# A change to a kernel

A Trainium2 kernel in raw Bass. Each change is traced through the code before it is run; then its result is given, and at the end why.

## The inputs

From the reference program:

~~~python
kernel_name = 'mk_decoder_postln_d1_seqx_r4_565eb8'
~~~

The reference program's inputs, by name, type and shape:

~~~text
x: float32 [8, 512, 256]
ctx_1024: float32 [8, 512, 256]
L0_attn_Wq: float32 [256, 256]
L0_attn_bq: float32 [256]
L0_attn_Wk: float32 [256, 64]
L0_attn_bk: float32 [64]
L0_attn_Wv: float32 [256, 64]
L0_attn_bv: float32 [64]
L0_attn_Wo: float32 [256, 256]
L0_attn_bo: float32 [256]
L0_xattn_W_Q: float32 [16, 256, 64]
L0_xattn_W_K: float32 [16, 256, 64]
L0_xattn_W_V: float32 [16, 256, 64]
L0_xattn_W_O: float32 [16, 64, 256]
L0_xattn_b_Q: float32 [16, 64]
L0_xattn_b_K: float32 [16, 64]
L0_xattn_b_V: float32 [16, 64]
L0_xattn_b_O: float32 [256]
L0_ffn_gate_w: float32 [256, 64]
L0_ffn_shared_gate_w: float32 [256, 1]
L0_ffn_shared_gate_up_w: float32 [256, 1024]
L0_ffn_shared_down_w: float32 [512, 256]
L0_ffn_expert_gate_up_w: float32 [64, 256, 256]
L0_ffn_expert_down_w: float32 [64, 128, 256]
~~~

## The kernel

This version passes the check below. Parts that the changes do not touch are left out, as marked.

~~~python
from contextlib import ExitStack
import concourse.bass as bass
from concourse import mybir
F32 = mybir.dt.float32
F32R = mybir.dt.float32r
BF16 = mybir.dt.bfloat16
U32 = mybir.dt.uint32
ALU = mybir.AluOpType
ACT = mybir.ActivationFunctionType
AX_X = mybir.AxisListType.X
P = 128
B, SEQ, D = 8, 512, 256
TOK = B * SEQ
NT = SEQ // P
DC = D // P
H = 16
UNITS = H // 2
HD1, KV1 = 16, 4
HD2 = 64
STEPS = UNITS * NT
E, TOPK, CAP = 64, 8, 128
FS = 512
FI = 128
ROW = D + E
# ... lines 25 to 31 left out
TURNS = E // EU
def self_attention_timeline():
    pairs = [(g, i) for g in range(KV1) for i in range(2 * NT)]
# ... lines 35 to 42 stand in the diff
        if x + AHEAD < len(pairs):
            order.append(("M", pairs[x + AHEAD]))
            if pairs[x + AHEAD][1] == 2 * NT - 1:
                later.append((x + 2, ("NT", pairs[x + AHEAD][0])))
        order.append(("X", (g, i)))
        for due in [d for d in later if d[0] <= x]:
            order.append(due[1])
            later.remove(due)
        if i % 2 == 1:
# ... lines 52 to 58 stand in the diff
    for n in range(STEPS + 3):
        score = [("S2", n)] if n < STEPS else []
        transposes = [("T2", n - 2)] if 0 <= n - 2 < STEPS else []
# ... lines 62 to 68 stand in the diff
        if n < STEPS and n % 2 == 0:
            order.append(("pick", n // 2))
# ... lines 71 to 83 stand in the diff
        "SM": ["sm"], "RS": ["rs"],
        "o1": ["o1"], "x1T": ["x1T"], "Q2": ["q2"], "K2": ["k2"], "PV2": ["PV2"], "o2": ["o2"], "x2T": ["x2T"],
        "gate": ["gate"], "keys": ["keys"], "down": ["down"]}
# ... lines 87 to 92 stand in the diff
            g_index[use, n] = len(g_index)
    NG = len(g_index)
    assert NG % 2 == 0
    s_index = {}
    for kind, n in order:
# ... lines 98 to 103 stand in the diff
            return stack.enter_context(nc.sbuf_tensor(name, shape, dt))
        def psum(name, shape, dt=F32):
            return stack.enter_context(nc.psum_tensor(name, shape, dt))
        def sem(name):
            return stack.enter_context(nc.semaphore(name))
        q_parts = nc.dram_tensor("q_parts", (2, H * HD1, SEQ), F32).ap()
# ... lines 110 to 118 left out
        wq1 = sb("wq1", [P, DC, H * HD1])
        wk1 = sb("wk1", [P, DC, KV1 * HD1])
        wv1 = sb("wv1", [P, DC, KV1 * HD1])
        wo1 = sb("wo1", [P, KV1, D])
        wq2 = sb("wq2", [P, DC, H * HD2])
        wk2 = sb("wk2", [P, DC, H * HD2])
        wv2 = sb("wv2", [P, DC, H * HD2])
        wo2 = sb("wo2", [P, UNITS, D])
        gw = sb("gw", [P, DC, E + 1])
        supw = sb("supw", [P, DC, 2 * FS])
        sdownw = sb("sdownw", [P, FS // P, D])
        bq1c = sb("bq1c", [P, DC])
        bk1c = sb("bk1c", [KV1 * HD1, 1])
        bv1r = sb("bv1r", [P, KV1 * HD1])
        bqc = sb("bqc", [P, UNITS])
        bkc = sb("bkc", [P, UNITS])
        bvc = sb("bvc", [P, UNITS])
        bo1r = sb("bo1r", [P, D])
        bo2r = sb("bo2r", [P, D])
# ... lines 138 to 140 left out
        xs = sb("xs", [P, NT, D])
        cs = sb("cs", [P, NT, D])
        xT = sb("xT", [P, DC, SEQ])
        cT = sb("cT", [P, DC, SEQ])
        x1s = sb("x1s", [P, NT, D])
        x2s = sb("x2s", [P, NT, ROW])
        parts = sb("parts", [P, 2, 2, SEQ], F32R)
        k1parts = sb("k1parts", [KV1 * HD1, 2, SEQ], F32R)
        q1st = sb("q1st", [P, 4, SEQ], F32R)
        k1st = sb("k1st", [P, KV1, SEQ], F32R)
        k2z = sb("k2z", [P, 2, 2, 2, SEQ], F32R)
        q_slots = [q1st[:, :, :], parts[:, :, :, :].rearrange("p a b n -> p (a b) n"),
                   k2z[:, 0, :, :, :].rearrange("p a b n -> p (a b) n")]
        KQ = 4 * HD1 + 1
        v1s = sb("v1s", [P, NT, KV1, 32])
        v2s = sb("v2s", [P, NT, H * HD2])
        negmax1 = sb("negmax1", [P, 2, 4, NT])
        negrow = sb("negrow", [4 * NT, P], F32R)
# ... lines 159 to 161 left out
        pT = sb("pT", [P, 2, 2, NT, SEQ])
# ... lines 163 to 177 left out
        keyv = probs[:, 1, 1, 0:NT * E].rearrange("p (t h e) -> p t h e", t=2, h=2)
        top8 = sb("top8", [P, NT, TOPK])
        gtmp = sb("gtmp", [P, NT, 4])
# ... lines 181 to 189 stand in the diff
        idx = sb("idx", [P, E], U32)
# ... lines 191 to 198 left out
        yo = xT[:, :, :].rearrange("p c (b n) -> p (c b) n", b=2)
        fin = [xs[:], x1s[:]]
# ... lines 201 to 207 stand in the diff
        consts = sem("consts")
        id_zero = sem("id_zero")
        ones_done = sem("ones_done")
        wprep = sem("wprep")
        g_ready = sem("g_ready")
        g_done = [sem("g_done0"), sem("g_done1")]
        hi_done = sem("hi_done")
        base1 = sem("base1")
        base2 = sem("base2")
        parts_out = sem("parts_out")
        kparts_out = sem("kparts_out")
        k1_in = sem("k1_in")
        q1_in = [sem(f"q1_in{i}") for i in range(3)]
        nm_in = [sem(f"nm_in{i}") for i in range(3)]
# ... lines 222 to 233 left out
        res_done = sem("res_done")
# ... lines 235 to 249 left out
        batch_out = sem("batch_out")
# ... lines 251 to 267 left out
        e_yo = sem("e_yo")
# ... lines 269 to 280 stand in the diff
            return g_done[g_index[use, n] % 2]
        def s_written(eng, b, kind, n):
            eng.wait_ge(s_ready, b * NS + s_index[kind, n] + 1)
        def s_landed(eng, b, *steps):
            need = {}
# ... lines 286 to 288 left out
            for k, count in sorted(need.items()):
                eng.wait_ge(s_done[k], 1 + b * (NS // 2) + count)
# ... lines 291 to 294 left out
        def alone(eng):
# ... lines 296 to 301 stand in the diff
        def turn(eng, copy, b, n):
            u, qt = n // NT, n % NT
            nk = qt + 1
            eng.wait_ge(t_ready, step_no(b, n) + 1)
            if u >= 2:
                g_written(eng, b, "PV2", u - 2)
            copy(pT[:, u % 2, :, 0:nk, qt * P:(qt + 1) * P],
                 T[:, :, 0:nk * P].rearrange("p j (k n) -> p j k n", k=nk)).then_inc(pt_ready, 1)
# ... lines 310 to 380 stand in the diff
                    if not first_turn:
                        sp.wait_ge(e_down, n + 1 - EU)
# ... lines 383 to 388 stand in the diff
                sp.dma_start(both[:, half * CAP:(half + 1) * CAP], found[half * E:(half + 1) * E, :]).then_inc(moved, 16)
            with sp.Fori(1, TURNS) as r:
                weights(r)
            for s in range(EU):
                sp.wait_ge(y_add[s], 16 * TURNS)
# ... lines 394 to 413 left out
        def _(pool):
# ... lines 415 to 430 left out
            nc.gpsimd.iota(token_key[:], pattern=[[-P, NT]], base=TOK, channel_multiplier=-1,
                           allow_small_or_imprecise_dtypes=True).then_inc(consts, 1)
            nc.gpsimd.iota(slot_no[:], pattern=[[0, 1]], base=0, channel_multiplier=1,
                           allow_small_or_imprecise_dtypes=True).then_inc(consts, 1)
            pool.wait_ge(id_zero, 2)
            nc.gpsimd.affine_select(out=ident[:], in_=ident[:], compare_op=ALU.not_equal, fill=1.0, base=0,
                                    pattern=[[-1, P]], channel_multiplier=1).then_inc(consts, 1)
            nc.gpsimd.affine_select(out=maskb[:], in_=maskb[:], compare_op=ALU.is_ge, fill=MASKED, base=0,
# ... lines 439 to 455 stand in the diff
                nc.gpsimd.tensor_scalar(varps[:], mv[:, :, 1], EPS, None, ALU.add).then_inc(ve_done, 1)
                pool.wait_ge(ve_done, k + 1)
                nc.gpsimd.tensor_tensor(rstd[:], varps[:], minus_half[:], ALU.pow).then_inc(rs_done, 1)
            with pool.Fori(0, B) as b:
                for kind, n in order:
                    if kind == "ln1":
                        inverse_deviation(2 * b)
# ... lines 463 to 471 stand in the diff
                                                ALU.add).then_inc(base2, 1)
                    elif kind == "keys":
                        pool.wait_ge(keyv_done, 1 + b + 1)
                        pool.dma_start(table[bass.ds(b * SEQ, SEQ), :].rearrange("(t p) n -> p t n", p=P), x2s[:]).then_inc(table_out, 16)
# ... lines 476 to 505 left out
            with pool.Fori(0, B) as b:
                inverse_deviation(2 * B + b)
        @block.tensor
# ... lines 509 to 523 stand in the diff
                for t in range(NT):
                    i = nc.tensor.transpose(dst[:, t * P:(t + 1) * P], src[:, t, c * P:(c + 1) * P], ident[:])
                i.then_inc(g_ready, 1)
            def product(dst, lhs, rhs):
                n = len(lhs)
                for i, (a, m) in enumerate(zip(lhs, rhs)):
                    last = nc.tensor.matmul(dst, a, m, start=(i == 0), stop=(i == n - 1))
                return last
            def scores(b, kind, n):
# ... lines 533 to 561 stand in the diff
                        if n == (0, 0):
                            pe.wait_ge(k1_in, 64 * (b + 1))
                        if i == 0:
                            pe.wait_ge(q1_in[g % 3], 80 * (b * (2 if g % 3 == 0 else 1) + g // 3 + 1))
# ... lines 566 to 584 left out
                    elif kind == "PV1":
                        g, kt = n
# ... lines 587 to 594 stand in the diff
                        if kt == NT - 1:
                            at.then_inc(z_ready, 1)
                    elif kind == "SM":
                        pe.wait_ge(z_copied, b * KV1 + n + 1)
# ... lines 599 to 602 left out
                    elif kind == "RS":
# ... lines 604 to 608 left out
                        at.then_inc(g_ready, 1)
# ... lines 610 to 615 stand in the diff
                            dst = bank(b, "o2", n, *(("PV2", u) for u in range(UNITS)))
# ... lines 617 to 620 left out
                        i.then_inc(g_ready, 1)
                    elif kind == "x1T":
# ... lines 623 to 632 stand in the diff
                        w = (qt + 1) * P
                        if qt == 0:
                            g_landed(pe, b, "q2", u)
# ... lines 636 to 639 left out
                        for j in range(2):
                            dst = bank2[:, j, 0:w]
                            hi = parts[:, u % 2, 0, qt * P:(qt + 1) * P]
# ... lines 643 to 656 left out
                    elif kind == "PV2":
# ... lines 658 to 665 left out
                        i.then_inc(g_ready, 1)
                    elif kind == "x2T":
# ... lines 668 to 673 stand in the diff
                                        [gw[:, c, :] for c in range(DC)])
                        i.then_inc(g_ready, 1)
# ... lines 676 to 734 left out
        def _(a):
            def evac(b, use, n, dst, bias=None):
                g_written(a, b, use, n)
                if bias is None:
                    nc.scalar.copy(dst, g_bank(use, n)).then_inc(g_sem(use, n), 1)
                else:
                    nc.scalar.activation(dst, g_bank(use, n), ACT.Identity, bias=bias).then_inc(g_sem(use, n), 1)
            def softmax(b, n):
# ... lines 743 to 746 left out
                for j in range(2):
# ... lines 748 to 773 stand in the diff
                        nc.scalar.activation(parts[:, n % 2, 0, :], g_bank("q2", n), ACT.Identity, bias=bqc[:, n:n + 1]).then_inc(hi_done, 1)
                    elif kind == "K2":
                        g_written(a, b, "k2", n)
# ... lines 777 to 779 left out
                        i.then_inc(hi_done, 1)
                    elif kind == "NT":
                        g_written(a, b, "nt", n)
                        if n >= 1:
                            a.wait_ge(nm_in[(n - 1) % 3], 16 * (b * (2 if (n - 1) % 3 == 0 else 1) + (n - 1) // 3 + 1))
                        nc.scalar.copy(negrow[:], g_bank("nt", n)[0:4 * NT, 0:P]).then_inc(g_sem("nt", n), 1)
# ... lines 786 to 791 stand in the diff
                        nc.scalar.copy(zT[:, n, :], T[:, n % 2, :]).then_inc(z_copied, 1)
# ... lines 793 to 798 left out
                    elif kind == "gate":
                        a.wait_ge(gmax_done, b + 1)
                        for t in range(NT):
                            nc.scalar.activation(gexp[:, t, :], g_bank("gate", 0)[:, t * (E + 1):t * (E + 1) + E], ACT.Exp,
                                                 bias=gneg[:, t:t + 1], accum_out=gsum[:, t:t + 1])
# ... lines 804 to 818 left out
            def experts(r, first_turn=False):
                for s in range(EU):
# ... lines 821 to 823 left out
                    nc.scalar.copy(xgT[:, s % PU, :], S[:, s % PU // 2, s % 2, 0:D]).then_inc(e_trs, 1)
# ... lines 825 to 827 left out
            with a.Fori(1, TURNS) as r:
                experts(r)
# ... lines 830 to 839 stand in the diff
                nc.vector.tensor_reduce(negmax[:, n % 4, :], s_slot("S2", n)[:, :, 0:w], AX_X, ALU.max, negate=True).then_inc(nm_ready, 1)
            def divide(b, n):
# ... lines 842 to 844 left out
                v.wait_ge(rr_ready, step_no(b, n) + 1)
# ... lines 846 to 859 stand in the diff
                                            ALU.subtract, ALU.mult).then_inc(ln_done, 1)
            def search(src, dst, r, at):
# ... lines 862 to 864 left out
                nc.vector.max(dst[:, 8 * r:8 * r + 8], src).then_inc(pick, 1)
                v.wait_ge(pick, at + 2 * r + 1)
                alone(v)
                nc.vector.match_replace(src, dst[:, 8 * r:8 * r + 8], src, 0.0).then_inc(pick, 1)
            nc.vector.memset(q1st[:].bitcast(F32), 0.0).then_inc(ones_done, 1)
            nc.vector.memset(parts[:].bitcast(F32), 0.0).then_inc(ones_done, 1)
            nc.vector.memset(k1st[KQ - 1:, :, :].bitcast(F32), 0.0).then_inc(ones_done, 1)
# ... lines 872 to 892 stand in the diff
                            nc.vector.tensor_copy(v2s[:, n // 2, 512:1024], g_bank("V2", n)).then_inc(g_sem("V2", n), 1)
# ... lines 894 to 905 stand in the diff
                            v.wait_ge(kept, 1 + b)
# ... lines 907 to 932 left out
                    elif kind in ("o1", "o2"):
                        tile = x1s if kind == "o1" else x2s
                        if n == 0:
                            v.wait_ge(*((base1, 1 + b + 1) if kind == "o1" else (base2, b + 1)))
                        g_written(v, b, kind, n)
                        dst = tile[:, 2 * n:2 * n + 2, 0:D]
# ... lines 939 to 948 stand in the diff
                        nc.vector.tensor_reduce(gneg[:], logits, AX_X, ALU.max, negate=True).then_inc(gmax_done, 1)
                        g_landed(v, b, "gate", 0)
# ... lines 951 to 1045 left out
            with v.Fori(0, B // 2) as k:
                for half in range(2):
                    v.wait_ge(f_in[half], 32 * (k + 1))
                    for t in range(2):
# ... lines 1050 to 1056 stand in the diff
        "L0_ffn_shared_gate_up_w", "L0_ffn_shared_down_w", "L0_ffn_expert_gate_up_w", "L0_ffn_expert_down_w"]
def kernel(**inputs):
# ... lines 1059 to 1064 left out
    for name in _INS:
        a = _np.ascontiguousarray(inputs[name])
        arrays[f"in_{name}_dram"] = a
        args.append(nc.dram_tensor(f"in_{name}_dram", a.shape, _mybir.dt.from_np(a.dtype), kind="ExternalInput").ap())
# ... lines 1069 to 1072 left out
~~~

## The check

Each version is built for the chip and then run in the instruction-level simulator with its race detector on. The run must end, and the outputs must be finite and agree with the reference within bounds. A version can fail by a data race, a semaphore race, a deadlock, NaN or inf, wrong values, a read of memory that it has not written, or a refusal by the build. The simulator fills memory that was never written with NaN and refuses most reads of bytes that still belong to an earlier tile. The race detector takes semaphore waits and drains, with what follows from them, as order. Queue order serves between TensorE's matmuls and transposes, except in the row-tile case below; on another engine it does not order a compute instruction's write after an earlier compute instruction's read, whatever the distance. It also counts as data races, when nothing orders them, two engines on one PSUM bank and 32-partition quadrant, reads included; two matmuls from different row tiles of one tiling mode into one bank and quadrant; and two Pool instructions in which different Q7 cores both read or both write the same 16 partitions, the cores being counted from each operand's start partition. A wait on an engine's compute instruction covers its earlier compute instructions. Most reads of SBUF or PSUM bytes last written under another tensor's name are refused, padding included.

## Change 1, to the kernel above

~~~diff
--- before.py
+++ after.py
@@ -35,8 +35,8 @@
     order, later = [], []
     for m in range(AHEAD):
         order.append(("M", pairs[m]))
-        if m % 3 == 0:
-            order.append(("V2", 1 + m // 3))
+        if m % 3 == 1:
+            order.append(("V2", m // 3))
         if m == 2 * NT:
             order.append(("NT", 0))
     for x, (g, i) in enumerate(pairs):
@@ -52,7 +52,7 @@
             later.append((x + 1, ("PV1", (g, i // 2))))
         if i == 2 * NT - 1:
             later += [(x + 2, ("E1", g)), (x + 3, ("SM", g)), (x + 5, ("RS", g))]
-    order += [("PV1", (KV1 - 1, NT - 1)), ("E1", KV1 - 1), ("V2", 5), ("SM", KV1 - 1), ("V2", 6), ("RS", KV1 - 1)]
+    order += [("PV1", (KV1 - 1, NT - 1)), ("E1", KV1 - 1), ("V2", 4), ("SM", KV1 - 1), ("V2", 5), ("RS", KV1 - 1)]
     return order
 def cross_attention_timeline(engine):
     order = [("Q2", 0)]
@@ -62,7 +62,7 @@
         division = [("R2", n - 1)] if 0 <= n - 1 < STEPS else []
         order += transposes + score if engine == "scalar" else score + division + transposes
         if n < STEPS and n // NT + 1 < UNITS:
-            if n % NT == 1:
+            if n % NT == 1 and n // NT >= 1:
                 order.append(("K2", n // NT + 1))
             if n % NT == 2:
                 order.append(("Q2", n // NT + 1))
@@ -71,13 +71,18 @@
         if n >= 3 and (n - 3) % NT == NT - 1:
             order.append(("PV2", (n - 3) // NT))
     return order
+def head_timeline():
+    return ([("xT", c) for c in range(DC)] + [("q1", c) for c in range(DC)] + [("k1", 0), ("v1", 0)] +
+            [("cT", c) for c in range(DC)])
 def batch_timeline(engine):
-    t = [("xT", c) for c in range(DC)] + [("q1", c) for c in range(DC)] + [("k1", 0), ("v1", 0)]
-    t += [("cT", c) for c in range(DC)] + [("V2", 0)]
-    t += self_attention_timeline()
-    t += [("o1", i) for i in range(2)] + [("V2", 7), ("K2", 0), ("ln1", 0)] + [("x1T", c) for c in range(DC)]
-    t += cross_attention_timeline(engine)
-    t += [("o2", i) for i in range(2)] + [("ln2", 0)] + [("x2T", c) for c in range(DC)]
+    t = self_attention_timeline()
+    fill = [("V2", 6), ("V2", 7), ("K2", 0), ("K2", 1)]
+    ln1 = [("ln1", 0), ("norm1", 0)]
+    t += [("o1", i) for i in range(2)] + (ln1 + fill if engine == "vector" else fill + ln1)
+    t += [("x1T", c) for c in range(DC)] + cross_attention_timeline(engine)
+    t += [("o2", i) for i in range(2)] + [("ln2", 0)]
+    head = head_timeline()
+    t += head[:3] + [("norm2", 0)] + head[3:] + [("x2T", c) for c in range(DC)]
     t += [("gate", 0), ("up", 0), ("up", 1), ("keys", 0), ("up", 2), ("up", 3)] + [("down", i) for i in range(2)]
     return t
 USES = {"xT": ["xT"], "q1": ["q1"], "k1": ["k1"], "v1": ["v1"], "cT": ["cT"], "V2": ["V2"], "NT": ["nt"],
@@ -87,6 +92,13 @@
 def build(nc, x, ctx, Wq1, bq1, Wk1, bk1, Wv1, bv1, Wo1, bo1, WQ, WK, WV, WO, bQ, bK, bV, bO,
           gate_w, sgate_w, sup_w, sdown_w, eup_w, edown_w, out):
     order = batch_timeline("tensor")
+    head = head_timeline()
+    g_first = {}
+    for kind, n in head:
+        for use in USES[kind]:
+            g_first[use, n] = len(g_first)
+    G0 = len(g_first)
+    assert G0 % 2 == 0
     g_index = {}
     for kind, n in order:
         for use in USES.get(kind, []):
@@ -98,6 +110,9 @@
         if kind in ("M", "X", "S2", "up"):
             s_index[kind, n] = len(s_index)
     NS = len(s_index)
+    HI_PARTS = ("q1", "k1", "K2", "Q2")
+    hi_first = {event: i for i, event in enumerate([event for event in head if event[0] in HI_PARTS])}
+    hi_index = {event: i for i, event in enumerate([event for event in batch_timeline("scalar") if event[0] in HI_PARTS])}
     assert NS % 2 == 0
     with ExitStack() as stack:
         def sb(name, shape, dt=F32):
@@ -181,9 +196,9 @@
         sig = sb("sig", [P, NT])
         keys = sb("keys", [P, CAP + SEQ // 2])
         found = sb("found", [P, CAP])
-        hid = v2s[:, 0:2, :].rearrange("p a (b n) -> p (a b) n", b=2)
-        tnh = v2s[:, 2, :].rearrange("p (s n) -> p s n", s=2)
-        y0s = v2s[:, 3, :].rearrange("p (t n) -> p t n", t=NT)
+        hid = pT[:, 0, 0, :, :]
+        tnh = pT[:, 0, 1, 0:2, :]
+        y0s = pT[:, 0, 1, 2:4, :].rearrange("p a (b n) -> p (a b) n", b=2)
         both = pT[0:E, 0, 1, 1, 0:2 * CAP]
         first = pT[0:E, 0, 1, 2, 0:CAP]
         idxf = pT[:, 0, 1, 3, 0:2 * E].rearrange("p (a e) -> p a e", a=2)
@@ -201,7 +216,10 @@
         fin1 = [cs[:], x2s[:, :, 0:D]]
         zero = sb("zero", [P, SEQ])
         zero_row = zero[0:1, :].rearrange("p (o n) -> p o n", o=1).to_broadcast([1, 4, SEQ])
-        w_in = sem("w_in")
+        w_head = sem("w_head")
+        w_values = sem("w_values")
+        w_cross = sem("w_cross")
+        w_ffn = sem("w_ffn")
         passed = sem("passed")
         x_in = sem("x_in")
         c_in = sem("c_in")
@@ -269,12 +287,18 @@
         y_add = [sem(f"y_add{i}") for i in range(EU)]
         f_in = [sem(f"f_in{i}") for i in range(2)]
         f_out = [sem(f"f_out{i}") for i in range(2)]
-        NW = 26
+        FIRST = None
+        def g_uses(b, use, n):
+            return g_first[use, n] + 1 if b is FIRST else G0 + b * NG + g_index[use, n] + 1
+        def g_done_count(b, k):
+            return 1 + k // 2 + 1 if b is FIRST else 1 + (G0 // 2) + b * (NG // 2) + k // 2 + 1
         def g_written(eng, b, use, n):
-            eng.wait_ge(g_ready, b * NG + g_index[use, n] + 1)
+            eng.wait_ge(g_ready, g_uses(b, use, n))
+        def head_no(b):
+            return 0 if b is FIRST else b + 1
         def g_landed(eng, b, use, n):
-            g = g_index[use, n]
-            eng.wait_ge(g_done[g % 2], 1 + b * (NG // 2) + g // 2 + 1)
+            g = (g_first if b is FIRST else g_index)[use, n]
+            eng.wait_ge(g_done[g % 2], g_done_count(b, g))
         def g_bank(use, n):
             return G[:, g_index[use, n] % 2, :]
         def g_sem(use, n):
@@ -296,6 +320,7 @@
             eng.sem_inc(passed, 1)
         def out_of(s):
             return [T, G][s % PU // 2][:, s % 2, :]
+        W_CROSS = 13
         ROUND_STEPS = 2 * CAP // 8
         def step_no(b, n):
             return b * STEPS + n
@@ -310,71 +335,60 @@
         block = stack.enter_context(nc.Block())
         @block.sync
         def _(sp):
-            loads = [
-                (wq1[:], Wq1.rearrange("(c p) n -> p c n", p=P)),
-                (wk1[:], Wk1.rearrange("(c p) n -> p c n", p=P)),
-                (wv1[:], Wv1.rearrange("(c p) n -> p c n", p=P)),
-                (bq1c[:], bq1.rearrange("(c p) -> p c", p=P)),
-                (bv1r[:], bv1.rearrange("(o n) -> o n", o=1).to_broadcast([P, KV1 * HD1])),
-                (bk1c[:], bk1.rearrange("(p o) -> p o", o=1)),
-                (bo1r[:], bo1.rearrange("(o n) -> o n", o=1).to_broadcast([P, D])),
-                (bo2r[:], bO.rearrange("(o n) -> o n", o=1).to_broadcast([P, D])),
-                (bqc[:], bQ.rearrange("(u j) e -> (j e) u", j=2)),
-                (bkc[:], bK.rearrange("(u j) e -> (j e) u", j=2)),
-                (bvc[:], bV.rearrange("(u j) e -> (j e) u", j=2)),
-                (wo2[:], WO.rearrange("(u j) e d -> (j e) u d", j=2)),
-                (gw[:, :, 0:E], gate_w.rearrange("(c p) n -> p c n", p=P)),
-                (gw[:, :, E:E + 1], sgate_w.rearrange("(c p) n -> p c n", p=P)),
-                (supw[:], sup_w.rearrange("(c p) n -> p c n", p=P)),
-                (sdownw[:], sdown_w.rearrange("(c p) n -> p c n", p=P)),
-            ]
-            for w, src in ((wq2, WQ), (wk2, WK), (wv2, WV)):
-                for c in range(DC):
-                    loads.append((w[:, c, :].rearrange("p (h e) -> p h e", h=H),
-                                  src[:, c * P:(c + 1) * P, :].rearrange("h p e -> p h e")))
-            sp.wait_ge(id_zero, 2)
-            for g in range(4):
-                loads.append((wo1[32 * g:32 * g + HD1, :, :],
-                              Wo1[4 * g * HD1:4 * (g + 1) * HD1, :].rearrange("(kv d) n -> d kv n", kv=KV1)))
-            assert len(loads) == NW, len(loads)
-            for dst, src in loads:
-                sp.dma_start(dst, src, allow_slow_non_contiguous=True).then_inc(w_in, 16)
-            with sp.Fori(0, B) as b:
-                sp.wait_ge(base1, 1 + b)
-                sp.dma_start(xs[:], x[bass.ds(b, 1)].rearrange("o (t p) d -> p (o t) d", p=P)).then_inc(x_in, 16)
-                sp.dma_start(cs[:], ctx[bass.ds(b, 1)].rearrange("o (t p) d -> p (o t) d", p=P)).then_inc(c_in, 16)
+            for dst, src in (
+                    (wq1[:], Wq1.rearrange("(c p) n -> p c n", p=P)),
+                    (bq1c[:], bq1.rearrange("(c p) -> p c", p=P)),
+                    (wk1[:], Wk1.rearrange("(c p) n -> p c n", p=P)),
+                    (bk1c[:], bk1.rearrange("(p o) -> p o", o=1)),
+                    (wv1[:], Wv1.rearrange("(c p) n -> p c n", p=P)),
+                    (bv1r[:], bv1.rearrange("(o n) -> o n", o=1).to_broadcast([P, KV1 * HD1])),
+                    (bo1r[:], bo1.rearrange("(o n) -> o n", o=1).to_broadcast([P, D]))):
+                sp.dma_start(dst, src, allow_slow_non_contiguous=True).then_inc(w_head, 16)
+            def load_inputs(batch):
+                sp.dma_start(xs[:], x[batch].rearrange("o (t p) d -> p (o t) d", p=P)).then_inc(x_in, 16)
+                sp.dma_start(cs[:], ctx[batch].rearrange("o (t p) d -> p (o t) d", p=P)).then_inc(c_in, 16)
+            def load_group(g):
+                dst = q_slots[g % 3]
+                for blk, part in enumerate((0, 1, 0, 1)):
+                    sp.dma_start(dst[blk * HD1:(blk + 1) * HD1, :, :].bitcast(F32),
+                                 q_parts[part, 4 * g * HD1:4 * (g + 1) * HD1, :].rearrange("(h d) n -> d h n", d=HD1)
+                                 ).then_inc(q1_in[g % 3], 16)
+                sp.dma_start(dst[KQ - 1:KQ, :, :].bitcast(F32), zero_row[:, :, :]).then_inc(q1_in[g % 3], 16)
+            def spread_parts(b):
                 for c in range(DC):
                     g_landed(sp, b, "q1", c)
                     for part in range(2):
                         sp.dma_start(q_parts[part, c * P:(c + 1) * P, :], parts[:, c, part, :].bitcast(F32)).then_inc(parts_out, 16)
                 g_landed(sp, b, "k1", 0)
                 sp.dma_start(k_parts.rearrange("s r n -> r s n"), k1parts[:].bitcast(F32)).then_inc(kparts_out, 16)
-                sp.wait_ge(kparts_out, 16 * (b + 1))
+                sp.wait_ge(kparts_out, 16 * (head_no(b) + 1))
                 for blk, part in enumerate((0, 0, 1, 1)):
                     sp.dma_start(k1st[blk * HD1:(blk + 1) * HD1, :, :].bitcast(F32),
                                  k_parts[part].rearrange("(h d) n -> d h n", d=HD1)).then_inc(k1_in, 16)
-                sp.wait_ge(parts_out, 1 + 64 * (b + 1))
-                def load_group(g):
-                    dst = q_slots[g % 3]
-                    for blk, part in enumerate((0, 1, 0, 1)):
-                        sp.dma_start(dst[blk * HD1:(blk + 1) * HD1, :, :].bitcast(F32),
-                                     q_parts[part, 4 * g * HD1:4 * (g + 1) * HD1, :].rearrange("(h d) n -> d h n", d=HD1)
-                                     ).then_inc(q1_in[g % 3], 16)
-                    sp.dma_start(dst[KQ - 1:KQ, :, :].bitcast(F32), zero_row[:, :, :]).then_inc(q1_in[g % 3], 16)
-                def place_maxima(g):
-                    g_landed(sp, b, "nt", g)
-                    sp.dma_start(q_slots[g % 3][KQ - 1:KQ, :, :].bitcast(F32),
-                                 negrow[:].bitcast(F32)).then_inc(nm_in[g % 3], 16)
+                sp.wait_ge(parts_out, 1 + 64 * (head_no(b) + 1))
                 for g in range(3):
                     load_group(g)
-                place_maxima(0)
-                place_maxima(1)
+                g_written(sp, b, "cT", 1)
+                sp.wait_ge(base1, 1 + head_no(b) + 1)
+            def place_maxima(b, g):
+                g_landed(sp, b, "nt", g)
+                sp.dma_start(q_slots[g % 3][KQ - 1:KQ, :, :].bitcast(F32),
+                             negrow[:].bitcast(F32)).then_inc(nm_in[g % 3], 16)
+            load_inputs(slice(0, 1))
+            sp.wait_ge(consts, 14)
+            sp.wait_ge(ones_done, 4)
+            spread_parts(FIRST)
+            with sp.Fori(0, B) as b:
+                load_inputs(bass.ds((b + 1) % B, 1))
+                place_maxima(b, 0)
+                place_maxima(b, 1)
                 s_written(sp, b, "X", (0, 2 * NT - 1))
                 load_group(3)
-                place_maxima(2)
-                place_maxima(3)
+                place_maxima(b, 2)
+                place_maxima(b, 3)
                 s_written(sp, b, "X", (2, 2 * NT - 1))
                 sp.dma_start(q_slots[2][KQ - 1:KQ, :, :].bitcast(F32), zero_row[:, :, :]).then_inc(zero_in, 16)
+                spread_parts(b)
             def weights(r, first_turn=False):
                 for s in range(EU):
                     n = r * EU + s
@@ -383,6 +397,7 @@
                     sp.dma_start(wup[:, s, :, :], eup_w[bass.ds(n, 1)].rearrange("o (c p) n -> p (o c) n", p=P)).then_inc(we_in[s], 16)
                     sp.dma_start(wdn[:, s, :], edown_w[bass.ds(n, 1)].rearrange("o p n -> p (o n)")).then_inc(we_in[s], 16)
             g_landed(sp, B - 1, "down", 1)
+            sp.wait_ge(batch_out, 1 + B)
             weights(0, first_turn=True)
             sp.wait_ge(pick, (B + 1) * ROUND_STEPS)
             for half in range(2):
@@ -439,17 +454,25 @@
                                     pattern=[[-1, P]], channel_multiplier=1).then_inc(consts, 1)
             pool.wait_ge(consts, 13)
             nc.gpsimd.tensor_copy(identb[:], ident[:]).then_inc(consts, 1)
+            pool.wait_ge(w_head, 16 * 7)
+            nc.gpsimd.tensor_scalar(wq1[:], wq1[:], HD1 ** -0.5, None, ALU.mult).then_inc(wprep, 1)
+            nc.gpsimd.tensor_scalar(bq1c[:], bq1c[:], HD1 ** -0.5, None, ALU.mult).then_inc(wprep, 1)
+            def residual1(b):
+                pool.wait_ge(x_in, 16 * (head_no(b) + 1))
+                if b is not FIRST:
+                    g_written(pool, b, "x1T", 1)
+                nc.gpsimd.tensor_tensor(x1s[:], xs[:], bo1r[:].rearrange("p (o n) -> p o n", o=1).to_broadcast([P, NT, D]),
+                                        ALU.add).then_inc(base1, 1)
+            residual1(FIRST)
+            pool.wait_ge(w_cross, 16 * W_CROSS)
+            nc.gpsimd.tensor_scalar(bqc[:], bqc[:], HD2 ** -0.5, None, ALU.mult).then_inc(wprep, 1)
+            nc.gpsimd.tensor_scalar(wq2[:], wq2[:], HD2 ** -0.5, None, ALU.mult).then_inc(wprep, 1)
             for i in range(4):
                 pool.dma_start(sums[1][i * 1024:(i + 1) * 1024, :].rearrange("(a p) n -> p a n", p=P),
                                zero[:, 0:D].rearrange("p (o n) -> p o n", o=1).to_broadcast([P, 8, D])).then_inc(zero_out, 16)
             for i in range(2):
                 pool.dma_start(sums[i][TOK:NROW, :], zero[:, 0:D]).then_inc(zero_out, 16)
             pool.dma_start(table[TOK:NROW, :], zero[:, 0:ROW]).then_inc(zero_out, 16)
-            pool.wait_ge(w_in, 16 * (NW))
-            nc.gpsimd.tensor_scalar(wq1[:], wq1[:], HD1 ** -0.5, None, ALU.mult).then_inc(wprep, 1)
-            nc.gpsimd.tensor_scalar(bq1c[:], bq1c[:], HD1 ** -0.5, None, ALU.mult).then_inc(wprep, 1)
-            nc.gpsimd.tensor_scalar(wq2[:], wq2[:], HD2 ** -0.5, None, ALU.mult).then_inc(wprep, 1)
-            nc.gpsimd.tensor_scalar(bqc[:], bqc[:], HD2 ** -0.5, None, ALU.mult).then_inc(wprep, 1)
             def inverse_deviation(k):
                 pool.wait_ge(ag_done, NT * (k + 1))
                 alone(pool)
@@ -463,9 +486,7 @@
                     elif kind == "ln2":
                         inverse_deviation(2 * b + 1)
                     if kind == "k1":
-                        pool.wait_ge(x_in, 16 * (b + 1))
-                        nc.gpsimd.tensor_tensor(x1s[:], xs[:], bo1r[:].rearrange("p (o n) -> p o n", o=1).to_broadcast([P, NT, D]),
-                                                ALU.add).then_inc(base1, 1)
+                        residual1(b)
                     elif kind == "ln1":
                         pool.wait_ge(ln_done, (2 * b + 1) * NT)
                         nc.gpsimd.tensor_tensor(x2s[:, :, 0:D], x1s[:], bo2r[:].rearrange("p (o n) -> p o n", o=1).to_broadcast([P, NT, D]),
@@ -509,15 +530,16 @@
         def _(pe):
             pe.wait_ge(consts, 14)
             pe.wait_ge(ones_done, 4)
-            pe.wait_ge(wprep, 4)
+            pe.wait_ge(wprep, 2)
             def bank(b, use, n, *results):
-                g = g_index[use, n]
-                need = {g % 2: g // 2}
+                index = g_first if b is FIRST else g_index
+                g = index[use, n]
+                need = {g % 2: g - 2}
                 for r in results:
-                    k = g_index[r]
-                    need[k % 2] = max(need.get(k % 2, 0), k // 2 + 1)
-                for k, count in sorted(need.items()):
-                    pe.wait_ge(g_done[k], 1 + b * (NG // 2) + count)
+                    need[index[r] % 2] = max(need.get(index[r] % 2, -2), index[r])
+                for parity, k in sorted(need.items()):
+                    if b is not FIRST or k >= 0:
+                        pe.wait_ge(g_done[parity], g_done_count(b, k))
                 return G[:, g % 2, :]
             def transposed(b, use, c, src):
                 dst = bank(b, use, c)
@@ -533,29 +555,37 @@
                 k = s_index[kind, n]
                 pe.wait_ge(s_done[k % 2], 1 + b * (NS // 2) + k // 2)
                 return S[:, k % 2, :, :]
+            def head_part(b, kind, n):
+                if kind == "xT":
+                    pe.wait_ge(x_in, 16 * (head_no(b) + 1))
+                    transposed(b, "xT", n, xs)
+                elif kind == "cT":
+                    pe.wait_ge(c_in, 16 * (head_no(b) + 1))
+                    transposed(b, "cT", n, cs)
+                elif kind == "q1":
+                    product(bank(b, "q1", n, ("xT", 0), ("xT", 1)), [wq1[:, c, n * P:(n + 1) * P] for c in range(DC)],
+                            [xT[:, c, :] for c in range(DC)]).then_inc(g_ready, 1)
+                elif kind == "k1":
+                    product(bank(b, "k1", 0)[0:KV1 * HD1, :], [wk1[:, c, :] for c in range(DC)],
+                            [xT[:, c, :] for c in range(DC)]).then_inc(g_ready, 1)
+                elif kind == "v1":
+                    dst = bank(b, "v1", 0)
+                    for t in range(NT):
+                        i = product(dst[:, t * 64:(t + 1) * 64], [xT[:, c, t * P:(t + 1) * P] for c in range(DC)],
+                                    [wv1[:, c, :] for c in range(DC)])
+                    i.then_inc(g_ready, 1)
+            for kind, n in head:
+                head_part(FIRST, kind, n)
+            for c in range(DC):
+                g_landed(pe, FIRST, "cT", c)
             with pe.Fori(0, B) as b:
                 for kind, n in order:
-                    if kind == "xT":
-                        pe.wait_ge(x_in, 16 * (b + 1))
-                        transposed(b, "xT", n, xs)
-                    elif kind == "cT":
-                        pe.wait_ge(c_in, 16 * (b + 1))
-                        transposed(b, "cT", n, cs)
-                    elif kind == "q1":
-                        product(bank(b, "q1", n, ("xT", 0), ("xT", 1)), [wq1[:, c, n * P:(n + 1) * P] for c in range(DC)],
-                                [xT[:, c, :] for c in range(DC)]).then_inc(g_ready, 1)
-                    elif kind == "k1":
-                        product(bank(b, "k1", 0)[0:KV1 * HD1, :], [wk1[:, c, :] for c in range(DC)],
-                                [xT[:, c, :] for c in range(DC)]).then_inc(g_ready, 1)
-                    elif kind == "v1":
-                        dst = bank(b, "v1", 0)
-                        for t in range(NT):
-                            i = product(dst[:, t * 64:(t + 1) * 64], [xT[:, c, t * P:(t + 1) * P] for c in range(DC)],
-                                        [wv1[:, c, :] for c in range(DC)])
-                        i.then_inc(g_ready, 1)
+                    if (kind, n) in head:
+                        head_part(b, kind, n)
                     elif kind == "V2":
                         t, half = n // 2, n % 2
-                        product(bank(b, "V2", n, ("cT", 0), ("cT", 1)), [cT[:, c, t * P:(t + 1) * P] for c in range(DC)],
+                        pe.wait_ge(w_values, 16 * DC) if n == 0 else None
+                        product(bank(b, "V2", n), [cT[:, c, t * P:(t + 1) * P] for c in range(DC)],
                                 [wv2[:, c, half * 512:(half + 1) * 512] for c in range(DC)]).then_inc(g_ready, 1)
                     elif kind == "M":
                         g, i = n
@@ -587,8 +617,6 @@
                         s_landed(pe, b, ("X", (g, 2 * kt)), ("X", (g, 2 * kt + 1)))
                         if kt == 0 and g >= 2:
                             pe.wait_ge(z_copied, b * KV1 + g - 1)
-                        if kt == 0:
-                            g_landed(pe, b, "v1", 0) if g == 0 else None
                         for h in range(4):
                             at = nc.tensor.matmul(T[32 * h:32 * h + 32, g % 2, :], v1s[:, kt, g, :], p1[:, kt, h, :],
                                                   start=(kt == 0), stop=(kt == NT - 1), skip_group_check=True)
@@ -610,6 +638,7 @@
                     elif kind in ("o1", "o2"):
                         w, chunks = (wo1, KV1) if kind == "o1" else (wo2, UNITS)
                         if kind == "o1":
+                            pe.wait_ge(w_cross, 16 * W_CROSS) if n == 0 else None
                             pe.wait_ge(z_divided, KV1 * (b + 1))
                             dst = bank(b, "o1", n)
                         else:
@@ -623,10 +652,12 @@
                         pe.wait_ge(ln_done, (2 * b + 1) * NT)
                         transposed(b, "x1T", n, x1s)
                     elif kind == "Q2":
+                        pe.wait_ge(wprep, 4) if n == 0 else None
                         product(bank(b, "q2", n, ("x1T", 0), ("x1T", 1)), [wq2[:, c, n * P:(n + 1) * P] for c in range(DC)],
                                 [xT[:, c, :] for c in range(DC)]).then_inc(g_ready, 1)
                     elif kind == "K2":
-                        product(bank(b, "k2", n, ("cT", 0), ("cT", 1)), [wk2[:, c, n * P:(n + 1) * P] for c in range(DC)],
+                        pe.wait_ge(w_cross, 16 * W_CROSS) if n == 0 else None
+                        product(bank(b, "k2", n), [wk2[:, c, n * P:(n + 1) * P] for c in range(DC)],
                                 [cT[:, c, :] for c in range(DC)]).then_inc(g_ready, 1)
                     elif kind == "S2":
                         u, qt = n // NT, n % NT
@@ -668,6 +699,7 @@
                         pe.wait_ge(ln_done, (2 * b + 2) * NT)
                         transposed(b, "x2T", n, x2s)
                     elif kind == "gate":
+                        pe.wait_ge(w_ffn, 16 * 4)
                         dst = bank(b, "gate", 0, ("x2T", 0), ("x2T", 1))
                         for t in range(NT):
                             i = product(dst[:, t * (E + 1):(t + 1) * (E + 1)], [xT[:, c, t * P:(t + 1) * P] for c in range(DC)],
@@ -748,26 +780,56 @@
                     i = nc.scalar.activation(probs[:, n % 2, j, 0:w], s_slot("S2", n)[:, j, 0:w], ACT.Exp, bias=negmax[:, n % 4, j:j + 1],
                                              accum_out=rowsum[:, n % 4, j:j + 1])
                 i.then_inc(s_sem("S2", n), 1)
+            for c in range(DC):
+                a.dma_start(wv2[:, c, :].rearrange("p (h e) -> p h e", h=H),
+                            WV[:, c * P:(c + 1) * P, :].rearrange("h p e -> p h e"), allow_slow_non_contiguous=True).then_inc(w_values, 16)
+            cross_loads = [
+                (bkc[:], bK.rearrange("(u j) e -> (j e) u", j=2)),
+                (bqc[:], bQ.rearrange("(u j) e -> (j e) u", j=2)),
+                (bvc[:], bV.rearrange("(u j) e -> (j e) u", j=2)),
+                (bo2r[:], bO.rearrange("(o n) -> o n", o=1).to_broadcast([P, D])),
+                (wo2[:], WO.rearrange("(u j) e d -> (j e) u d", j=2)),
+            ]
+            for w, src in ((wk2, WK), (wq2, WQ)):
+                for c in range(DC):
+                    cross_loads.append((w[:, c, :].rearrange("p (h e) -> p h e", h=H),
+                                        src[:, c * P:(c + 1) * P, :].rearrange("h p e -> p h e")))
+            a.wait_ge(id_zero, 2)
+            for g in range(4):
+                cross_loads.append((wo1[32 * g:32 * g + HD1, :, :],
+                                    Wo1[4 * g * HD1:4 * (g + 1) * HD1, :].rearrange("(kv d) n -> d kv n", kv=KV1)))
+            assert len(cross_loads) == W_CROSS
+            for dst, src in cross_loads:
+                a.dma_start(dst, src, allow_slow_non_contiguous=True).then_inc(w_cross, 16)
+            for dst, src in ((gw[:, :, 0:E], gate_w), (gw[:, :, E:E + 1], sgate_w), (supw[:], sup_w), (sdownw[:], sdown_w)):
+                a.dma_start(dst, src.rearrange("(c p) n -> p c n", p=P), allow_slow_non_contiguous=True).then_inc(w_ffn, 16)
             a.wait_ge(consts, 14)
             a.wait_ge(ones_done, 4)
-            a.wait_ge(wprep, 4)
+            a.wait_ge(wprep, 2)
+            def head_part(b, kind, n):
+                if kind == "xT":
+                    evac(b, kind, n, xT[:, n, :])
+                elif kind == "cT":
+                    evac(b, kind, n, cT[:, n, :])
+                elif kind == "q1":
+                    g_written(a, b, "q1", n)
+                    a.wait_ge(parts_out, 1 + 64 * head_no(b))
+                    nc.scalar.activation(parts[:, n, 0, :], g_bank("q1", n), ACT.Identity, bias=bq1c[:, n:n + 1]).then_inc(hi_done, 1)
+                elif kind == "k1":
+                    g_written(a, b, "k1", 0)
+                    nc.scalar.activation(k1parts[:, 0, :], g_bank("k1", 0)[0:64, :], ACT.Identity, bias=bk1c[:]).then_inc(hi_done, 1)
+            for kind, n in head:
+                head_part(FIRST, kind, n)
             with a.Fori(0, B) as b:
                 for kind, n in batch_timeline("scalar"):
-                    if kind in ("xT", "x1T", "x2T"):
+                    if (kind, n) in head:
+                        head_part(b, kind, n)
+                    elif kind in ("x1T", "x2T"):
                         evac(b, kind, n, xT[:, n, :])
-                    elif kind == "cT":
-                        evac(b, kind, n, cT[:, n, :])
-                    elif kind == "q1":
-                        g_written(a, b, "q1", n)
-                        a.wait_ge(parts_out, 1 + 64 * b)
-                        nc.scalar.activation(parts[:, n, 0, :], g_bank("q1", n), ACT.Identity, bias=bq1c[:, n:n + 1]).then_inc(hi_done, 1)
-                    elif kind == "k1":
-                        g_written(a, b, "k1", 0)
-                        nc.scalar.activation(k1parts[:, 0, :], g_bank("k1", 0)[0:64, :], ACT.Identity, bias=bk1c[:]).then_inc(hi_done, 1)
                     elif kind == "V2":
                         if n >= NT or n % 2 == 0:
-                            if n == 6:
-                                a.wait_ge(batch_out, 1 + b)
+                            if n == 0:
+                                a.wait_ge(w_cross, 16 * W_CROSS)
                             evac(b, "V2", n, v2s[:, n // 2, n % 2 * 512:(n % 2 + 1) * 512])
                     elif kind == "Q2":
                         g_written(a, b, "q2", n)
@@ -786,6 +848,8 @@
                     elif kind == "X":
                         g, i = n
                         s_written(a, b, "X", n)
+                        if n == (0, 0):
+                            a.wait_ge(batch_out, 1 + b)
                         nc.scalar.activation(p1[:, i // 2, 2 * (i % 2):2 * (i % 2) + 2, :], s_slot("X", n), ACT.Exp).then_inc(s_sem("X", n), 1)
                     elif kind == "E1":
                         a.wait_ge(z_ready, b * KV1 + n + 1)
@@ -830,10 +894,9 @@
             hidden(TURNS, -1)
         @block.vector
         def _(v):
-            def low_part(b, use, n, dst, src, bias, hi, count):
-                v.wait_ge(hi_done, count)
+            def low_part(b, event, dst, src, bias, hi):
+                v.wait_ge(hi_done, hi_first[event] + 1 if b is FIRST else len(hi_first) + b * len(hi_index) + hi_index[event] + 1)
                 return nc.vector.scalar_tensor_tensor(out=dst, in0=src, scalar=bias, in1=hi.bitcast(F32), op0=ALU.add, op1=ALU.subtract)
-            HI = DC + 1 + 2 * UNITS
             def maxima(b, n):
                 w = (n % NT + 1) * P
                 s_written(v, b, "S2", n)
@@ -846,14 +909,16 @@
                 for j in range(2):
                     i = nc.vector.tensor_scalar(probs[:, n % 2, j, 0:w], probs[:, n % 2, j, 0:w], rrow[:, n % 4, j:j + 1], None, ALU.mult)
                 i.then_inc(pn_ready, 1)
-            def layernorm(k, tile):
-                v.wait_ge(res_done, 2 * (k + 1))
-                for t in range(NT):
+            def statistics(k, tile, half):
+                v.wait_ge(res_done, 2 * k + half + 1)
+                for t in (2 * half, 2 * half + 1):
                     nc.vector.bn_stats(stats[:, t, :], tile[:, t, 0:D]).then_inc(st_done, 1)
+            def aggregate(k):
                 v.wait_ge(st_done, NT * (k + 1))
                 alone(v)
                 for t in range(NT):
                     nc.vector.bn_aggr(mv[:, t, :], stats[:, t, :]).then_inc(ag_done, 1)
+            def normalize(k, tile):
                 v.wait_ge(rs_done, k + 1)
                 for t in range(NT):
                     nc.vector.tensor_scalar(tile[:, t, 0:D], tile[:, t, 0:D], mv[:, t, 0:1], rstd[:, t:t + 1],
@@ -872,21 +937,24 @@
             v.wait_ge(ones_done, 3)
             nc.vector.memset(k1st[KQ - 1:KQ, :, :].bitcast(F32), 1.0).then_inc(ones_done, 1)
             v.wait_ge(consts, 14)
-            v.wait_ge(wprep, 4)
+            v.wait_ge(wprep, 2)
+            def head_part(b, kind, n):
+                if kind == "q1":
+                    low_part(b, ("q1", n), parts[:, n, 1, :], g_bank("q1", n), bq1c[:, n:n + 1], parts[:, n, 0, :]).then_inc(g_sem("q1", n), 1)
+                elif kind == "k1":
+                    low_part(b, ("k1", 0), k1parts[:, 1, :], g_bank("k1", 0)[0:64, :], bk1c[:], k1parts[:, 0, :]).then_inc(g_sem("k1", 0), 1)
+                elif kind == "v1":
+                    g_written(v, b, "v1", 0)
+                    for t in range(NT):
+                        i = nc.vector.tensor_tensor(v1s[:, t, :, 0:HD1], g_bank("v1", 0)[:, t * 64:(t + 1) * 64].rearrange("p (h d) -> p h d", h=KV1),
+                                                    bv1r[:].rearrange("p (h d) -> p h d", h=KV1), ALU.add)
+                    i.then_inc(g_sem("v1", 0), 1)
+            for kind, n in head:
+                head_part(FIRST, kind, n)
             with v.Fori(0, B) as b:
                 for kind, n in batch_timeline("vector"):
-                    if kind == "q1":
-                        low_part(b, "q1", n, parts[:, n, 1, :], g_bank("q1", n), bq1c[:, n:n + 1], parts[:, n, 0, :],
-                                 b * HI + n + 1).then_inc(g_sem("q1", n), 1)
-                    elif kind == "k1":
-                        low_part(b, "k1", 0, k1parts[:, 1, :], g_bank("k1", 0)[0:64, :], bk1c[:], k1parts[:, 0, :],
-                                 b * HI + DC + 1).then_inc(g_sem("k1", 0), 1)
-                    elif kind == "v1":
-                        g_written(v, b, "v1", 0)
-                        for t in range(NT):
-                            i = nc.vector.tensor_tensor(v1s[:, t, :, 0:HD1], g_bank("v1", 0)[:, t * 64:(t + 1) * 64].rearrange("p (h d) -> p h d", h=KV1),
-                                                        bv1r[:].rearrange("p (h d) -> p h d", h=KV1), ALU.add)
-                        i.then_inc(g_sem("v1", 0), 1)
+                    if (kind, n) in head:
+                        head_part(b, kind, n)
                     elif kind == "V2":
                         if n < NT and n % 2 == 1:
                             g_written(v, b, "V2", n)
@@ -894,12 +962,11 @@
                     elif kind == "K2":
                         for j in range(2):
                             r = slice(64 * j, 64 * j + 64)
-                            i = low_part(b, "k2", n, k2z[r, j, n % 2, 1, :], g_bank("k2", n)[r, :], bkc[r, n:n + 1],
-                                         k2z[r, j, n % 2, 0, :], b * HI + DC + 1 + 2 * n + 1)
+                            i = low_part(b, ("K2", n), k2z[r, j, n % 2, 1, :], g_bank("k2", n)[r, :], bkc[r, n:n + 1],
+                                         k2z[r, j, n % 2, 0, :])
                         i.then_inc(g_sem("k2", n), 1)
                     elif kind == "Q2":
-                        low_part(b, "q2", n, parts[:, n % 2, 1, :], g_bank("q2", n), bqc[:, n:n + 1], parts[:, n % 2, 0, :],
-                                 b * HI + DC + 1 + 2 * n + 2).then_inc(g_sem("q2", n), 1)
+                        low_part(b, ("Q2", n), parts[:, n % 2, 1, :], g_bank("q2", n), bqc[:, n:n + 1], parts[:, n % 2, 0, :]).then_inc(g_sem("q2", n), 1)
                     elif kind == "pick":
                         if n == 0:
                             v.wait_ge(keys_in, 1 + b)
@@ -939,10 +1006,11 @@
                         nc.vector.tensor_tensor(dst, g_bank(kind, n).rearrange("p (t n) -> p t n", t=2), dst, ALU.add).then_inc(res_done, 1)
                         v.wait_ge(res_done, 4 * b + (0 if kind == "o1" else 2) + n + 1)
                         v.sem_inc(g_sem(kind, n), 1)
-                    elif kind == "ln1":
-                        layernorm(2 * b, x1s)
-                    elif kind == "ln2":
-                        layernorm(2 * b + 1, x2s)
+                        statistics(2 * b + (kind == "o2"), tile, n)
+                    elif kind in ("ln1", "ln2"):
+                        aggregate(2 * b + (kind == "ln2"))
+                    elif kind in ("norm1", "norm2"):
+                        normalize(2 * b + (kind == "norm2"), x1s if kind == "norm1" else x2s)
                     elif kind == "gate":
                         g_written(v, b, "gate", 0)
                         logits = g_bank("gate", 0)[:, 0:NT * (E + 1)].rearrange("p (t e) -> p t e", t=NT)[:, :, 0:E]
@@ -1050,7 +1118,9 @@
                         part = slice(2 * t, 2 * t + 2)
                         nc.vector.tensor_tensor(fin[half][:, part, :], fin[half][:, part, :], fin1[half][:, part, :],
                                                 ALU.add).then_inc(res_done, 1)
-                    layernorm(2 * B + 2 * k + half, fin[half])
+                        statistics(2 * B + 2 * k + half, fin[half], t)
+                    aggregate(2 * B + 2 * k + half)
+                    normalize(2 * B + 2 * k + half, fin[half])
 _INS = ["x", "ctx_1024", "L0_attn_Wq", "L0_attn_bq", "L0_attn_Wk", "L0_attn_bk", "L0_attn_Wv", "L0_attn_bv",
         "L0_attn_Wo", "L0_attn_bo", "L0_xattn_W_Q", "L0_xattn_W_K", "L0_xattn_W_V", "L0_xattn_W_O",
         "L0_xattn_b_Q", "L0_xattn_b_K", "L0_xattn_b_V", "L0_xattn_b_O", "L0_ffn_gate_w", "L0_ffn_shared_gate_w",
~~~

### Trace

1. The diff, hunk by hunk.
   - V2 steps are renumbered: 0..3 inside the M lead, 4 and 5 at the end of self attention.
   - `("K2", 1)` leaves the cross timeline.
   - `head_timeline` (xT, q1, k1, v1, cT) runs once before the loop, then at the tail of each batch. V2 6/7 and K2 0/1 become filler around ln1, and norm1/norm2 are split off.
   - `g_first`, `G0`, `hi_first` and `hi_index` are added.
   - `hid`, `tnh` and `y0s` move from `v2s` to `pT`.
   - `w_in` splits into `w_head`, `w_values`, `w_cross`, `w_ffn`.
   - The count helpers take `FIRST`.
   - Sync gets `load_inputs`, `spread_parts` and a `batch_out` wait. Pool gets `residual1`.
   - PE gets new `bank` arithmetic and loses cT and v1 waits.
   - Scalar issues weight DMAs, and its `batch_out` wait moves from V2 6 to X (0,0).
   - Vector splits `layernorm` in three.

2. Does bank parity agree between `g_first` and `g_bank`, which uses `g_index` only? In `g_first`: xT 0,1; q1 2,3; k1 4; v1 5; cT 6,7; G0 = 8. In a batch before the head: V2 8, NT 4, SM 4, RS 4, o1 2, K2 8, x1T 2, Q2 8, PV2 8, o2 2, which is 50 if E1 takes no bank. The head then sits at 50..57, with the same parities. x2T, gate, keys and down make NG = 64, even. This needs V2 3 at m = 10, so AHEAD of at least 11; that line is left out. The old form (`m % 3 == 0` giving V2 1..4) fits 10 to 12. At 10 the assert on NG would trip; nothing printed says 10.

3. `g_done_count` on first trips: FIRST k=0 gives 2; b=0, k=-2 gives 1+4-1+1 = 5, which is the start value 1 plus four FIRST evacuations per parity. b=1, k=-2 gives 5+32 = 37. These are consistent. For FIRST with g < 2 the wait is skipped and the banks are fresh.

4. V2 and K2 no longer name cT as a result. Can PE read `cT` early? For b=0 PE waits `g_landed(pe, FIRST, "cT", c)`. For b≥1, cT 0/1 are 56/57 of the previous batch, and x2T at 58/59 waits for 56/57 through `bank`. That closes it. The removed v1 wait: v1 is 55 (or 5) and cT 1 at 57 (or 7) waits for exactly that index, so PV1 stays ordered.

5. Weights. w_head: 7 DMAs, Pool waits 112, then two wprep increments; PE, scalar and vector wait wprep 2, covering wk1, bk1c, wv1 and bv1r. w_values: 32 before V2 0. w_cross: 5+4+4 = 13, waited in full by Pool, by PE at o1 and K2 0, and by scalar at V2 0. bqc and wq2 are scaled by Pool; PE waits wprep 4 before Q2 0, and scalar reads bqc after `g_written(q2)`, so it inherits that. Vector reads bkc after `hi_done`, behind scalar's w_cross wait. w_ffn 64 precedes gate, and up and down follow on PE. 7+2+13+4 = 26, the old NW. Partial DMA counts do not mislead, since each wait takes the full total, as the Trainium skill's DMA page asks.

6. Sync reuse. `load_inputs` overwrites xs and cs; before it `spread_parts` waits `g_written(cT, 1)`, covering the PE transposes, and base1 at 1+head_no+1 (2 for FIRST, 3 for b=0), covering Pool's read of xs. q1_in for slot 0: FIRST 80, load_group(3) 160, `spread_parts(0)` 240; PE waits 80, 160, and at b=1 80·(2+0+1) = 240. Slot 1: 80, 160. k1_in: 64, 128 against 64·(b+1). All match.

7. Does load_group for the next batch overwrite `parts` or `k2z` while S2 reads them? It comes after q1 landed, and PE's q1 follows every S2; a wait on an engine's compute instruction covers its earlier compute instructions. q_parts and k_parts are rewritten after PE consumed q1_in and k1_in. k1parts is likewise ordered through k1_in. Row 64 of slot 2, zeroed under `zero_in`, is rewritten only after that point as well. No gap.

8. `residual1(b)` writes x1s on Pool, which read x1s at ln1. Queue order alone does not order a write after a read there. Between them, Pool waits `ag_done` at ln2; vector produced it after waiting base2, which the reading instruction increments. PE's reads are covered by `g_written(x1T, 1)`. Vector's o1 waits base1 1+b+1, which FIRST satisfies at b=0.

9. `hi_done`: FIRST gives 3, each batch 16+3 = 19, one increment per event; vector looks events up in the scalar order, so the early K2 1 is counted correctly. K2 0 and 1 write different parities of k2z, after the last M. Vector runs norm1 before K2; PE runs K2 before x1T, which waits ln_done. Pool's ln1 needs only ag_done, so no cycle forms. norm2 after q1 0 waits rs_done from Pool, which stands before k1 in Pool's order; again no cycle.

10. `hid`, `tnh`, `y0s` in pT[:,0]: shapes [P,4,512], [P,2,512], [P,4,256] match the old ones. Writers follow PE's PV2 and up. The y0s DMA must finish before pT is rewritten: scalar waits batch_out 1+b at X (0,0), and the later `turn` copies follow through PE. The definition of `p1` is left out; its extent equals pT's, so a view is plausible and the wait precedes its first write. After the loop Sync waits batch_out 1+B before filling `both`.

11. Layernorm split: `statistics` waits 2k+half+1; for o1 that is 4b+n+1, the count just produced. The next statistics come after normalize, which waits rs_done behind Pool's ag_done wait, so the reuse of stats, and of mv against Pool's read, is ordered; normalize's own reads of mv are covered by the `st_done` wait before the next bn_aggr. In the last phase k = 2B+2k+half with t as the half gives the right totals.

12. The last trip runs a surplus head with batch (7+1)%8 = 0. Its load_group DMAs into q1st, parts and k2z are awaited by nothing printed. Whether expert tiles alias these buffers is in left-out lines, so this stays a risk without a finding.

13. Forecast: every traced count and reuse closes. The riskiest new access is V2's read of `cT` across the loop edge, closed by x2T's `bank` wait on 56/57; next is y0s in pT, closed by `a.wait_ge(batch_out, 1 + b)`. The residual doubt is the surplus head's unawaited DMAs, which would be a data race. A pass is expected.

Verdict before the run: it passes the check (chance of passing: 70 in 100).

### Result

The version failed with a semaphore race.

~~~text
SemaphoreRace: The program ends on core 0 but no engine of the core is ordered after these semaphore increments. Wait for each on core 0 before the program ends (a plain Pool drain also waits for Pool's own DMAs):
  semaphore $120 q1_in0: SP (I-171) (incremented it to 1360)
  semaphore $121 q1_in1: SP (I-176) (incremented it to 720)
  semaphore $122 q1_in2: SP (I-181) (incremented it to 720)
~~~

## Trying a fix

The message says that the program can end with the last increments of `q1_in0`, `q1_in1` and `q1_in2` ordered before nothing. `spread_parts(FIRST)` adds 80 to each through `load_group`. Each of the eight trips adds 160 to slot 0 and 80 to slots 1 and 2, giving 80 * 17 = 1360 and 80 * 9 = 720. PE's waits in the last trip reach only 1280, 640 and 640. The line that set this off is the `spread_parts(b)` at the end of Sync's loop: its load in trip 7 serves a ninth batch that never runs. The repair has to wait for the full totals. Sync is a fitting place, before `weights(0, first_turn=True)`, because its expert DMAs then follow too. `k1_in` has the same surplus: 576 reached, 512 awaited in print, so it is included.

~~~diff
--- before.py
+++ after.py
@@ -399,4 +399,7 @@
             g_landed(sp, B - 1, "down", 1)
             sp.wait_ge(batch_out, 1 + B)
+            sp.wait_ge(k1_in, 64 * (B + 1))
+            for i in range(3):
+                sp.wait_ge(q1_in[i], 80 * ((2 if i == 0 else 1) * B + 1))
             weights(0, first_turn=True)
             sp.wait_ge(pick, (B + 1) * ROUND_STEPS)
~~~

The four waits ask for 576, 1360, 720 and 720, which are exactly the totals Sync's own earlier DMAs produce, so they cannot hang, and they order the surplus loads before the end. Expert work that follows Sync's weight or `moved` DMAs is covered as well. The remaining risk is a tile alias in left-out lines that another engine writes before those DMAs, or a second unawaited semaphore that the message did not list. Chance of passing: 88 in 100.

The patched version passed the check.

The pass confirms that waiting for the full totals orders the end of the program; the patched version was not run on a chip. The patch cures this fault, and the surplus head still runs. Waiting for the full totals was not the only possible repair, as the try has it: not issuing the surplus loads in the last trip would also leave no such increment. It gives up issuing the first expert weights while those loads are in flight. The `k1_in` wait was not tested alone, so the run does not show that it was needed. The doubt about tile aliases rested on left-out lines.

## Why change 1 failed

The deciding rule is in the message: before the program ends, some engine of the core must be ordered after each DMA increment. Before the change, the loads stood at the head of each trip, and PE's waits in the same batch took the last increments.

No printed line uses the surplus rows. The Trainium skill's DMA page says that only the full count shows landing. Whether later tiles alias these slots is unprinted, so harm on a chip is unclear.

The trace in hindsight. Step 12 found the place, "awaited by nothing printed", and set it aside as "a risk without a finding", treating the only danger as a data race through aliasing. That no DMA increment may be left unordered at the program's end was not considered.

Step 6 tested `q1_in` on early trips and closed with "All match". Carrying the same arithmetic to the last trip, and comparing it with the totals reached, needed only printed lines. By the printed waits `k1_in` falls short too, 512 against 576, but the message does not list it, and the printed lines do not show what orders its last increments.

Step 13 then forecast a pass, with the doubt named as a data race. The patched version waits for the totals before `weights(0, first_turn=True)`, and its run reported no data race either.

Step 9 is too narrow where it says that Pool's ln1 needs only `ag_done`. That holds for `inverse_deviation`, which gives `rs_done`, but the same branch then runs `pool.wait_ge(ln_done, (2 * b + 1) * NT)` before it writes `x2s`. Its conclusion stands: `rs_done` comes first, so no cycle forms.

The counts G0 = 8 and 13 cross loads hold, and so does NG = 64 under step 2's reading of the left-out lines.

To carry over. When a prefetch moves to the tail of a loop, add up every DMA semaphore to its final value and compare it with the highest count that any wait reaches, in the last trip or after it. Where the waits fall short, look for another order that covers the remaining increments. A surplus load with unused data still needs an engine ordered after its increment.
